# A change to a kernel

A Trainium2 kernel in Tile for eight cores. Each change is traced through the code before it is run; then its result is given, and at the end why.

## The inputs

From the reference program:

~~~python
kernel_name = 'mk_cond_resid_d2_seqx_r2_fb6e60'
~~~

The reference program's inputs, by name, type and shape, before any split over the cores:

~~~text
x: bfloat16 [8, 512, 512]
cond_1024: bfloat16 [8, 512]
L0_cond_Wx: bfloat16 [512, 2048]
L0_cond_Wh: bfloat16 [512, 2048]
L0_cond_b: bfloat16 [2048]
L1_cond_conv_b: bfloat16 [512]
L1_cond_Wp: bfloat16 [512, 128]
L1_cond_bp: bfloat16 [128]
L1_cond_Ws: bfloat16 [512, 64]
L1_cond_bs: bfloat16 [64]
L1_cond_A_log: bfloat16 [64]
L1_cond_dt_log: bfloat16 [64]
L1_cond_Wo: bfloat16 [64, 512]
L1_cond_bo: bfloat16 [512]
~~~

## The kernel

This version passes the check below.

~~~python
import ml_dtypes
import numpy as np
import concourse.bass as bass
from concourse import mybir
from concourse.libnrt import (
    PhysicalAddress,
    get_dma_mask_from_physical,
    logical_to_physical_core_id,
)
BF = mybir.dt.bfloat16
F16 = mybir.dt.float16
F32 = mybir.dt.float32
AF = mybir.ActivationFunctionType
ALU = mybir.AluOpType
ET = mybir.EngineType
P = 128
B, T, D, H = 8, 512, 512, 512
L = 11
NC = -(-T // L)
TP = NC * L
K = 8
KT = D // P
J0 = 4
ROUNDS = 3
S0 = 2
SW = NC + S0 + 1
NW = NC + 1
QW = [sum(1 for c in range(NC) if c * L + j < T) for j in range(L)]
QO = [sum(QW[:j]) for j in range(L)]
CQ = [0, 12, 24, 35, 47]
SEGS = [(0, 6, 47), (6, 11, 46)]
PE_A = ("x1 x0 x3 x2 X1 X0 k21 k22 k20 k00 k02 k12 k32 k30 k11 k10 k13 k31 k01 k33 k03 k23 "
        "O21 O31 O11 O01 O20 O10 O00 O30")
ACT_A = "s2 t2 s0 t0 s1 t1 t3 s3 o1 c2 o0 c0 c1 c3"
DVE_A = "p2 p0 s2 p1 s0 p3 s1 s3 h2 h0 h1 h3"
PE_F = ("x3 x2 x1 k20 k21 k22 O21 k02 k00 k10 k12 k30 k33 k32 O31 O11 k01 O01 k23 k31 k11 k13 O10 O30 O00 k03 O20 "
        "c0 c2 c1 c3")
ACT_F = "t2 s2 s0 t0 t1 s1 t3 s3 c2 o1 o0 c0 c1 c3"
DVE_F = "b0 a1 p2 s2 p0 a0 p1 s0 p3 s1 h2 s3 h0 h1 h3"
ORDER_A, ORDER_F = (PE_A, ACT_A, DVE_A), (PE_F, ACT_F, DVE_F)
H_F = [int(o[1]) for o in DVE_F.split() if o[0] == "h"]
NPAIR = [2, 1, 1, 1, 1, 1, 1]
TOL = 2.0 ** -7
def input_shard_spec():
    return {"x": (("core_a", "core_b", "hbm"), None, None)}
def kernel(tc, ins, outs):
    nc = tc.nc
    out = outs[0]
    x = ins["x"]
    pid = nc.gpsimd.partition_id()
    with tc.sbuf_pool(name="w", bufs=1) as wp, tc.sbuf_pool(name="s", bufs=2) as sp, \
            tc.psum_pool(name="ps", bufs=1) as pp:
        def sb(shape, dt, name):
            return wp.tile(shape, dt, name=name)
        def ps(shape, dt, tag):
            return pp.tile(shape, dt, name=tag)
        ident = sb([P, P], BF, "ident")
        ident_d = nc.inline_tensor(np.eye(P).astype(ml_dtypes.bfloat16), name="ident_tab")
        nc.sync.dma_start(out=ident[:], in_=ident_d[:])
        warm = sb([P, 512], BF, "warm")
        nc.vector.memset(warm[:], 0.0)
        xn = sb([P, 4, D], BF, "xn")
        xr = x[0].rearrange("(i p) d -> p i d", p=P)
        for i in range(0, 4, 2):
            nc.sync.dma_start(out=xn[:, i:i + 2], in_=xr[:, i:i + 2])
        Wx = sb([P, KT, 4 * H], BF, "Wx")
        Wh = sb([P, KT, 4 * H], BF, "Wh")
        wxr = ins["L0_cond_Wx"].rearrange("(k p) n -> p k n", p=P)
        whr = ins["L0_cond_Wh"].rearrange("(k p) n -> p k n", p=P)
        rows = sb([16, P], BF, "rows")
        rows5 = sb([5, P], BF, "rows5")
        rows64 = sb([2, 64], BF, "rows64")
        bsr = sb([1, 64], BF, "bsr")
        condr = sb([8, D], BF, "condr")
        for lo, hi in ((0, 1), (1, 2), (2, 4)):
            nc.sync.dma_start(out=Wx[:, :, lo * H:hi * H], in_=wxr[:, :, lo * H:hi * H])
        nc.scalar.dma_start(out=rows[:], in_=ins["L0_cond_b"].rearrange("(r p) -> r p", p=P))
        nc.scalar.dma_start(out=rows64[0:1, :], in_=ins["L1_cond_A_log"].rearrange("(r p) -> r p", p=64))
        nc.scalar.dma_start(out=rows64[1:2, :], in_=ins["L1_cond_dt_log"].rearrange("(r p) -> r p", p=64))
        nc.sync.dma_start(out=condr[:], in_=ins["cond_1024"][:, :])
        nc.sync.dma_start(out=rows5[0:4, :], in_=ins["L1_cond_conv_b"].rearrange("(r p) -> r p", p=P))
        nc.sync.dma_start(out=rows5[4:5, :], in_=ins["L1_cond_bp"].rearrange("(r p) -> r p", p=P))
        nc.sync.dma_start(out=bsr[:], in_=ins["L1_cond_bs"].rearrange("(r p) -> r p", p=64))
        for lo, hi in ((0, 2), (2, 4)):
            nc.sync.dma_start(out=Wh[:, lo:hi, :], in_=whr[:, lo:hi, :])
        Wp = sb([P, KT, P], BF, "Wp")
        nc.sync.dma_start(out=Wp[:], in_=ins["L1_cond_Wp"].rearrange("(k p) n -> p k n", p=P))
        Ws = sb([P, KT, P], BF, "Ws")
        nc.gpsimd.memset(Ws[:], 0.0)
        nc.sync.dma_start(out=Ws[:, :, 0:64], in_=ins["L1_cond_Ws"].rearrange("(k p) n -> p k n", p=P))
        Wo = sb([65, D], BF, "Wo")
        nc.sync.dma_start(out=Wo[0:64, :], in_=ins["L1_cond_Wo"][:, :])
        nc.sync.dma_start(out=Wo[64:65, :], in_=ins["L1_cond_bo"].rearrange("(r p) -> r p", r=1))
        def spin(n, tag):
            pw = ps([P, 512], F32, tag)
            for _ in range(n):
                nc.tensor.matmul(pw[:], lhsT=warm[:, 0:P], rhs=warm[:], start=True, stop=True)
        Hs = [[sb([P, SW], F16, f"h{g}_{p}") for p in range(2)] for g in range(KT)]
        GC = [sb([P, 2, SW], F16, f"gc{g}") for g in range(KT)]
        x1 = [sb([P, L, NW], BF, f"x1_{g}") for g in range(KT)]
        x1t = [sb([P, NC, L], BF, f"x1t_{g}") for g in range(KT)]
        for g in range(KT):
            nc.gpsimd.memset(GC[g][:], 0.0)
        xT = sb([P, KT, NC, L], BF, "xT")
        xTf = xT[:].rearrange("p k c j -> p k (c j)")
        nc.gpsimd.memset(xTf[:, :, T:TP], 0.0)
        scr = sb([P, 2], F32, "scr")
        cols = sb([P, 16], F32, "cols")
        bpc = sb([P, 1], F32, "bpc")
        c64 = sb([64, 3], F32, "c64")
        cbT = sb([P, KT], BF, "cbT")
        condT = sb([P, KT, 8], F32, "condT")
        sps = sb([64, 2], F32, "sps")
        def transpose_x():
            nc.scalar.activation(scr[:, 0:1], warm[:, 0:1], AF.Softplus)
            spin(7, "g3")
            for i in range(4):
                px = ps([P, KT, P], BF, f"g{i}")
                for k in range(KT):
                    nc.tensor.transpose(px[:, k, :], xn[:, i, k * P:(k + 1) * P], ident[:])
                if i % 2:
                    nc.scalar.copy(xTf[:, :, i * P:(i + 1) * P], px[:])
                else:
                    nc.vector.tensor_copy(xTf[:, :, i * P:(i + 1) * P], px[:])
            spin(4, "u")
        def small_a():
            p6 = ps([64, 4], BF, "g1")
            nc.tensor.transpose(p6[:, 0:2], rows64[:], ident[0:2, 0:2])
            nc.vector.tensor_copy(c64[:, 0:2], p6[:, 0:2])
            nc.scalar.activation(sps[:], c64[:, 0:2], AF.Softplus)
            nc.scalar.activation(scr[0:64, 0:1], sps[:, 0:1], AF.Sigmoid)
            pt = ps([P, 16], BF, "g0")
            nc.tensor.transpose(pt[:], rows[:], ident[0:16, 0:16])
            nc.vector.tensor_copy(cols[:], pt[:])
        def small_b():
            pc = ps([P, KT, 8], BF, "g2")
            for k in range(KT):
                nc.tensor.transpose(pc[:, k, :], condr[:, k * P:(k + 1) * P], ident[0:8, 0:8])
            nc.vector.tensor_copy(condT[:], pc[:])
            for g in range(KT):
                for p in range(2):
                    nc.gpsimd.tensor_copy(Hs[g][p][:, 1:2], condT[:, g, bass.ds(pid, 1)])
            p5 = ps([P, 6], BF, "g3")
            nc.tensor.transpose(p5[:, 0:5], rows5[:], ident[0:5, 0:5])
            nc.vector.tensor_copy(cbT[:], p5[:, 0:4])
            nc.vector.tensor_copy(bpc[:], p5[:, 4:5])
            pbs = ps([64, 2], BF, "g1")
            nc.tensor.transpose(pbs[:, 0:1], bsr[:], ident[0:1, 0:1])
            nc.vector.tensor_copy(c64[:, 2:3], pbs[:, 0:1])
        dec1 = sb([64, 1], F32, "dec1")
        decay = sb([64, P], F32, "decay")
        def params():
            nc.gpsimd.tensor_mul(dec1[:], sps[:, 0:1], sps[:, 1:2])
            nc.gpsimd.tensor_scalar(dec1[:], dec1[:], -1.0, 1.0, ALU.mult, ALU.add)
            nc.gpsimd.memset(decay[:], 1.0)
            nc.gpsimd.tensor_scalar_mul(decay[:], decay[:], dec1[:])
        xw = sb([P, L, 4 * KT, NC], BF, "xw")
        XB = ["proj", "u", "o0", "o1"]
        def slot(g, gate):
            return 12 + g if gate == 2 else 3 * g + min(gate, 2)
        def xproj(po, m, j0, j1, start):
            g, gate = m % 4, m // 4
            for k in range(KT):
                nc.tensor.matmul(po, lhsT=Wx[:, k, gate * H + g * P:gate * H + (g + 1) * P],
                                 rhs=xT[:, k, :, j0:j1], start=start and k == 0, stop=(k == KT - 1),
                                 skip_group_check=True)
        def xevac(po, m, j0, j1):
            g, gate = m % 4, m // 4
            bias = cols[:, gate * 4 + g:gate * 4 + g + 1]
            dst = xw[:, j0:j1, slot(g, gate), :]
            src = po.rearrange("p c j -> p j c")
            if m % 2:
                nc.vector.tensor_scalar_add(dst, src, bias)
            else:
                nc.scalar.activation(dst, src, AF.Identity, bias=bias)
        manual = tc.manual_schedule(engines={ET.PE, ET.Activation, ET.DVE})
        manual.__enter__()
        transpose_x()
        small_a()
        for m in range(16):
            px = ps([P, NC, L - J0], F32, XB[m % 4])
            xproj(px[:], m, J0, L, True)
            xevac(px[:], m, J0, L)
            if m == 11:
                small_b()
                params()
        manual.__exit__(None, None, None)
        Wc = sb([P, KT, K, P], BF, "Wc")
        def fold(k, tap):
            nc.gpsimd.tensor_scalar_mul(Wc[:, k, tap, :], Wp[:, k, :], condT[:, k, tap:tap + 1])
        steps = [(0, j) for j in range(J0, L)] + [(r, j) for r in range(1, ROUNDS) for j in range(L)]
        pproj = pu = None
        def conv(j, k):
            for tap in range(K):
                jo = j + K - 1 - tap
                sh = jo // L
                jo %= L
                w = QW[jo]
                nc.tensor.matmul(pproj[:, QO[jo] + sh:QO[jo] + w], lhsT=Wc[:, k, tap, :],
                                 rhs=x1[k][:, j, 0:w - sh],
                                 start=conv.first and tap == 0, stop=(j == L - 1 and conv.n == KT - 1 and tap == K - 1),
                                 skip_group_check=True)
            nc.tensor.matmul(pu[:, QO[j]:QO[j] + QW[j]], lhsT=Ws[:, k, :], rhs=x1[k][:, j, 0:QW[j]],
                             start=conv.first, stop=(j == L - 1 and conv.n == KT - 1),
                             skip_group_check=True)
            conv.first = False
            conv.n = (conv.n + 1) % KT
        conv.first = True
        conv.n = 0
        pairs = [0, 2, 4, 6, 12, 14, 8, 10]
        ones = sb([P, 1], BF, "ones")
        nc.gpsimd.memset(ones[:], 1.0)
        signs = sb([P, 4, P], BF, "signs")
        for k, f in enumerate((1.0, 0.5, -1.0, -0.5)):
            nc.gpsimd.tensor_scalar_mul(signs[:, k, :], ident[:], f)
        okf = sb([P, 2], BF, "okf")
        mx = sb([P, 2], F32, "mx")
        oki = sb([1, 1], mybir.dt.int32, "oki")
        okn = sb([1, 1], F32, "okn")
        okr = sb([1, 16], F32, "okr")
        nc.gpsimd.memset(okr[:], 0.0)
        ends = sb([P, 2, KT, NC], F16, "ends")
        def end(cur, w, g):
            return (GC[g][:, 1] if w else Hs[g][cur])[:, S0:S0 + NC - 1]
        def residual(pd, cur, w):
            for n, g in enumerate(H_F):
                nc.tensor.matmul(pd[:, g], lhsT=signs[:, 2 + w, :], rhs=ends[:, w, g, 0:NC - 1],
                                 start=n == 0, stop=False, skip_group_check=True)
                nc.tensor.matmul(pd[:, g], lhsT=signs[:, w, :], rhs=end(cur, w, g),
                                 start=False, stop=n == KT - 1, skip_group_check=True)
        def step(cur, j, first, last, npair, order):
            pe, act, dve = order
            off = S0 - 1 if j == 0 else S0
            if first:
                gp = [xw[:, j, 3 * g:3 * g + 3] for g in range(KT)]
                op_ = [xw[:, j, 12 + 2 * o:14 + 2 * o] for o in range(2)]
            else:
                gp = [ps([P, 3, NC], F32, f"g{g}")[:] for g in range(KT)]
                op_ = [ps([P, 2, NC], F32, f"o{o}")[:] for o in range(2)]
            fresh = {("x", g) for g in range(KT)} | {("X", o) for o in range(2)}
            left = {t + str(g): KT for t in "kO" for g in range(KT)}
            for op in pe.split():
                a = int(op[1])
                if op[0] in "xX" and not first:
                    dst = (gp[a] if op[0] == "x" else op_[a]).rearrange("p a c -> p (a c)")
                    lo, n = (3 * a, 3) if op[0] == "x" else (12 + 2 * a, 2)
                    nc.tensor.matmul(dst, lhsT=ident[:], rhs=xw[:, j, lo:lo + n].rearrange("p a c -> p (a c)"),
                                     start=True, stop=False, skip_group_check=True)
                    fresh.discard((op[0], a))
                elif op[0] in "kO" and not first:
                    b = int(op[2])
                    left[op[0] + op[2]] -= 1
                    if op[0] == "k":
                        blocks = [(gp[b][:, i], gate, b) for i, gate in enumerate((0, 1, 3))]
                    else:
                        blocks = [(op_[b][:, i], 2, 2 * b + i) for i in range(2)]
                    for dst, gate, g in blocks:
                        key = ("x" if op[0] == "k" else "X", b)
                        nc.tensor.matmul(dst, lhsT=Wh[:, a, gate * H + g * P:gate * H + (g + 1) * P],
                                         rhs=Hs[a][1 - cur][:, off:off + NC],
                                         start=key in fresh, stop=left[op[0] + op[2]] == 0, skip_group_check=True)
                        fresh.discard(key)
                elif op[0] == "c" and last and j > 0:
                    conv(j - 1, a)
            late = []
            for _ in range(npair):
                m = pairs.pop(0)
                po = ps([P, 2, NC, J0], F32, XB[len(pairs) % 2])
                for i in range(2):
                    xproj(po[:, i], m + i, 0, J0, i == 0)
                late += [(po[:, i], m + i) for i in range(2)]
            gt, og, ab, tcn = {}, {}, {}, {}
            lag = []
            def add(eng, g):
                eng.tensor_add(x1[g][:, j, 0:NC], xT[:, g, :, j], Hs[g][cur][:, S0:S0 + NC])
            act, dve = act.split(), [op for op in dve.split() if not first or op[0] not in "ab"]
            done = set()
            added = {op[1] for op in dve if op[0] == "b"}, {op[1] for op in dve if op[0] == "a"}
            def wait(op):
                if op[0] == "c":
                    return "s" + op[1] not in done
                return op[1] in added[op[0] == "o"] and ("a" if op[0] == "o" else "b") + op[1] not in done
            while act or dve:
                while act and not wait(act[0]):
                    op = act.pop(0)
                    g = int(op[1])
                    if op[0] == "s":
                        gt[g] = sp.tile([P, 2, NW], F16, name=f"gt{g}")
                        nc.scalar.activation(gt[g][:, :, 0:NC], gp[g][:, 0:2], AF.Sigmoid)
                    elif op[0] == "t":
                        nc.scalar.activation(GC[g][:, 0, off:off + NC], gp[g][:, 2], AF.Tanh)
                    elif op[0] == "o":
                        og[g] = sp.tile([P, 2, NW], F16, name=f"og{g}")
                        nc.scalar.activation(og[g][:, :, 0:NC], op_[g], AF.Sigmoid)
                    else:
                        tcn[g] = sp.tile([P, NW], F16, name=f"tc{g}")
                        nc.scalar.activation(tcn[g][:, 0:NC], GC[g][:, 1, S0:S0 + NC], AF.Tanh)
                    done.add("a" + op)
                while dve:
                    op = dve[0]
                    g = int(op[1])
                    if op[0] in "ab":
                        n, lo = (3, 3 * g) if op[0] == "b" else (2, 12 + 2 * g)
                        t = sp.tile([P, n, NW], F32, name=f"pre{op}")
                        src = gp if op[0] == "b" else op_
                        nc.vector.tensor_add(t[:, :, 0:NC], src[g], xw[:, j, lo:lo + n])
                        src[g] = t[:, :, 0:NC]
                        done.add(op)
                        dve.pop(0)
                        continue
                    need = {"p": {"as" + op[1], "at" + op[1]}, "s": set(),
                            "h": {"ac" + op[1], f"ao{g // 2}"}}[op[0]]
                    if not need <= done:
                        break
                    dve.pop(0)
                    if op[0] == "p":
                        ab[g] = sp.tile([P, 2, NW], F16, name=f"ab{g}")
                        nc.vector.tensor_mul(ab[g][:, :, 0:NC], gt[g][:, :, 0:NC], GC[g][:, :, off:off + NC])
                    elif op[0] == "s":
                        nc.vector.tensor_add(GC[g][:, 1, S0:S0 + NC], ab[g][:, 0, 0:NC], ab[g][:, 1, 0:NC])
                        done.add(op)
                    else:
                        nc.vector.tensor_mul(Hs[g][cur][:, S0:S0 + NC], og[g // 2][:, g % 2, 0:NC], tcn[g][:, 0:NC])
                        if last and (j < L - 1 or g == H_F[0]):
                            add(nc.gpsimd, g)
                        elif last:
                            for q in lag:
                                add(nc.vector, q)
                            lag[:] = [g]
            for g in lag:
                add(nc.vector, g)
            for po, m in late:
                xevac(po, m, 0, J0)
            if last:
                for g in H_F:
                    nc.gpsimd.tensor_copy(x1t[g][:, :, j], x1[g][:, j, 0:NC])
        folds = [(k, tap) for k in range(KT) for tap in range(K)]
        mine = [sb([P, D], BF, f"mine{i}") for i in range(4)]
        every = [sb([P, B, D], BF, f"every{i}") for i in range(4)]
        Bt = sb([64, TP], BF, "Bt")
        Ct = sb([64, TP], BF, "Ct")
        v = sb([64, TP], BF, "v")
        st = sb([64, T], F32, "st")
        y = sb([65, T], BF, "y")
        nc.gpsimd.memset(y[64:65], 1.0)
        pbias = sb([P, 1], F32, "pbias")
        def ssm(cur, check):
            def tmaj(t, j0, j1, w):
                return t[:].rearrange("p (c j) -> p j c", j=L)[:, j0:j1, 0:w]
            def qmaj(t, lo, hi, j0, j1, w):
                return t[lo:hi, QO[j0]:QO[j0] + (j1 - j0) * w].rearrange("p (j c) -> p j c", c=w)
            def vout(j0, j1, w):
                nc.vector.scalar_tensor_tensor(tmaj(v, j0, j1, w), qmaj(pu, 0, 64, j0, j1, w), c64[:, 2:3],
                                               tmaj(Bt, j0, j1, w), ALU.add, ALU.mult)
            def spb(j0, j1, w):
                nc.scalar.activation(tmaj(Bt, j0, j1, w), qmaj(pproj, 0, 64, j0, j1, w), AF.Softplus, bias=pbias[0:64])
            def tanhc(i):
                c0, c1 = CQ[i], CQ[i + 1]
                for j0, j1, w in SEGS:
                    hi = min(c1, w)
                    nc.scalar.activation(tmaj(Ct, j0, j1, hi)[:, :, c0:], qmaj(pproj, 64, 128, j0, j1, w)[:, :, c0:hi],
                                         AF.Tanh, bias=pbias[64:128])
            def scan(i):
                s = slice(i * P, (i + 1) * P)
                nc.vector.tensor_tensor_scan(st[:, s], decay[:], v[:, s], 0.0 if i == 0 else st[:, i * P - 1:i * P],
                                             ALU.mult, ALU.add)
            def yout(i):
                s = slice(i * P, (i + 1) * P)
                nc.vector.scalar_tensor_tensor(y[0:64, s], st[:, s], sps[:, 1:2], Ct[:, s], ALU.mult, ALU.mult)
                nc.tensor.matmul(po[i][:], lhsT=y[:, s], rhs=Wo[:], start=False, stop=True, skip_group_check=True)
            def evac(i):
                if i % 2:
                    nc.vector.tensor_copy(mine[i][:], po[i][:])
                else:
                    nc.scalar.copy(mine[i][:], po[i][:])
            nc.scalar.activation(scr[:, 1:2], warm[:, 0:1], AF.Softplus)
            if check:
                pd = [ps([P, KT, NC - 1], F32, f"o{w}") for w in range(2)]
                residual(pd[1], cur, 1)
                nc.vector.tensor_reduce(mx[:, 1:2], pd[1][:], mybir.AxisListType.XY, ALU.max, apply_absolute_value=True)
            for n, k in enumerate(H_F):
                if check and n == KT - 2:
                    residual(pd[0], cur, 0)
                conv(L - 1, k)
            if check:
                nc.vector.tensor_reduce(mx[:, 0:1], pd[0][:], mybir.AxisListType.XY, ALU.max, apply_absolute_value=True)
                nc.vector.tensor_scalar(okf[:], mx[:], TOL, None, ALU.is_le)
            for seg in SEGS:
                spb(*seg)
                vout(*seg)
            po = [ps([P, D], F32, f"g{i}") for i in range(4)]
            for i in range(4):
                for k in H_F:
                    nc.tensor.matmul(po[i][:, k * P:(k + 1) * P],
                                     lhsT=x1t[k][:].rearrange("p c j -> p (c j)")[:, i * P:(i + 1) * P],
                                     rhs=ident[:], start=(k == H_F[0]), stop=False, skip_group_check=True)
                if check and i == 0:
                    pok = ps([1, 2], F32, "o1")
                    nc.tensor.matmul(pok[:], lhsT=ones[:], rhs=okf[:], start=True, stop=True)
                    nc.vector.tensor_copy(okr[:, 0:2], pok[:])
            if check:
                spin(4, "o0")
            scan(0)
            scan(1)
            tanhc(0)
            yout(0)
            scan(2)
            tanhc(1)
            yout(1)
            scan(3)
            evac(0)
            tanhc(2)
            yout(2)
            evac(1)
            tanhc(3)
            yout(3)
            evac(2)
            evac(3)
        with tc.manual_schedule(engines={ET.PE, ET.Activation, ET.DVE}):
            for n, (r, j) in enumerate(steps):
                last = r == ROUNDS - 1
                if last and j == 0:
                    pproj = ps([P, T], F32, "proj")
                    pu = ps([P, T], F32, "u")
                step(n % 2, j, n == 0, last, NPAIR[n] if n < len(NPAIR) else 0,
                     ORDER_F if n and not r or last and j > 0 else ORDER_A)
                if r == ROUNDS - 2 and j == L - 1:
                    for w in (1, 0):
                        for g in range(KT):
                            nc.gpsimd.tensor_copy(ends[:, w, g, 0:NC - 1], end(n % 2, w, g))
                if r == 0 and not pairs or r == 1:
                    for _ in range(4):
                        if folds:
                            fold(*folds.pop(0))
                if r == 1 and j == 0:
                    pb = ps([P, 1], F32, "proj")
                    for k in range(KT):
                        nc.tensor.matmul(pb[:], lhsT=Wp[:, k, :], rhs=cbT[:, k:k + 1],
                                         start=(k == 0), stop=(k == KT - 1))
                    nc.vector.tensor_add(pbias[:], pb[:], bpc[:])
            ssm(n % 2, True)
        flags = sb([1, B, 16], F32, "flags")
        manual = tc.manual_schedule(engines={ET.SP, ET.DVE})
        manual.__enter__()
        with tc.collective(replica_groups=[list(range(8))], shared_outs=[e[:] for e in every] + [flags[:]],
                           sems=5) as cc:
            cc.remote_dma_broadcast_einops(flags[:], okr[:], remote_sem=cc.sems[4], repeat="R p f -> S p R f")
            cc.wait_inc(cc.sems[4], 16, acquire=[flags[:]])
            nc.vector.tensor_reduce(okn[:], flags[:], mybir.AxisListType.XY, ALU.add)
            nc.vector.tensor_copy(oki[:], okn[:])
            for arm in tc.SwitchCoreId([ET.Pool, ET.SP], n=128):
                rank = arm.logical % 8
                base = arm.logical - rank
                phys = [logical_to_physical_core_id(base + r, arm.node_id_4, trn_type="TRN2") for r in range(8)]
                if rank:
                    pa = PhysicalAddress.from_phys(phys[0], node_id=arm.node_id_4)
                    for i in range(4):
                        cc.remote_dma(every[i][:, rank, :], mine[i][:], remote_sem=cc.sems[i],
                                      pid=pa.pnc, routing_id=pa.rid,
                                      dma_engine_mask=get_dma_mask_from_physical(phys[rank], phys[0]))
                else:
                    cc.wait_entry_barrier(synchronizes=[e[:] for e in every])
                    total = sum(bin(get_dma_mask_from_physical(phys[r], phys[0])).count("1") for r in range(1, 8))
                    for i in range(4):
                        nc.sync.dma_start(out=out[0, i * P:(i + 1) * P, :], in_=mine[i][:])
                    for i in range(4):
                        cc.wait_inc(cc.sems[i], total, acquire=[every[i][:]])
                        nc.sync.dma_start(out=out[1:B, i * P:(i + 1) * P, :].rearrange("b p d -> p b d"),
                                          in_=every[i][:, 1:B, :])
        ok = nc.values_load(oki[:], min_val=0, max_val=2 * B * P)
        manual.__exit__(None, None, None)
        with tc.If(ok < 2 * B * P):
            with tc.For_i(0, NC):
                for j in range(L):
                    step((j + 1) % 2, j, False, False, 0, ORDER_A)
                for g in range(KT):
                    nc.vector.tensor_copy(Hs[g][0][:, S0:S0 + NC], Hs[g][1][:, S0:S0 + NC])
            conv.first = True
            for j in range(L):
                step((j + 1) % 2, j, False, True, 0, ORDER_F)
            ssm(1, False)
            with tc.collective(replica_groups=[list(range(8))], shared_outs=[e[:] for e in every], sems=4) as cc:
                for i in range(4):
                    cc.remote_dma_broadcast_einops(every[i][:], mine[i][:], remote_sem=cc.sems[i],
                                                   repeat="R p d -> S p R d")
                for i in range(4):
                    cc.wait_inc(cc.sems[i], 16, acquire=[every[i][:]])
            for i in range(4):
                nc.scalar.dma_start(out=out[:, i * P:(i + 1) * P, :].rearrange("b p d -> p b d"), in_=every[i][:])
~~~

## The check

Each version is built for the chip and then run in the instruction-level simulator with its race detector on. The run must end, and the outputs must be finite and agree with the reference within bounds. A version can fail by a data race, a semaphore race, a deadlock, NaN or inf, wrong values, a read of memory that it has not written, or a refusal by the build. The simulator fills memory that was never written with NaN and refuses most reads of bytes that still belong to an earlier tile. Tile gives a tile its slot at its first write; tiles of one tag take their slots in the order in which the code first writes them, while other ready work may be reordered; a deadlock over slots is found when the kernel is built.

## Change 1, to the kernel above

~~~diff
--- before.py
+++ after.py
@@ -33,8 +33,7 @@
         "O21 O31 O11 O01 O20 O10 O00 O30")
 ACT_A = "s2 t2 s0 t0 s1 t1 t3 s3 o1 c2 o0 c0 c1 c3"
 DVE_A = "p2 p0 s2 p1 s0 p3 s1 s3 h2 h0 h1 h3"
-PE_F = ("x3 x2 x1 k20 k21 k22 O21 k02 k00 k10 k12 k30 k33 k32 O31 O11 k01 O01 k23 k31 k11 k13 O10 O30 O00 k03 O20 "
-        "c0 c2 c1 c3")
+PE_F = ("x3 x2 x1 k20 k21 k22 O21 k02 k00 k10 k12 k30 k33 k32 O31 O11 k01 O01 k23 k31 k11 k13 O10 O30 O00 k03 O20")
 ACT_F = "t2 s2 s0 t0 t1 s1 t3 s3 c2 o1 o0 c0 c1 c3"
 DVE_F = "b0 a1 p2 s2 p0 a0 p1 s0 p3 s1 h2 s3 h0 h1 h3"
 ORDER_A, ORDER_F = (PE_A, ACT_A, DVE_A), (PE_F, ACT_F, DVE_F)
@@ -190,21 +189,29 @@
             nc.gpsimd.tensor_scalar_mul(Wc[:, k, tap, :], Wp[:, k, :], condT[:, k, tap:tap + 1])
         steps = [(0, j) for j in range(J0, L)] + [(r, j) for r in range(1, ROUNDS) for j in range(L)]
         pproj = pu = None
-        def conv(j, k):
-            for tap in range(K):
-                jo = j + K - 1 - tap
-                sh = jo // L
-                jo %= L
+        def conv(j, k, n=1):
+            def mm(po, lhsT, jo, sh, ji, m):
                 w = QW[jo]
-                nc.tensor.matmul(pproj[:, QO[jo] + sh:QO[jo] + w], lhsT=Wc[:, k, tap, :],
-                                 rhs=x1[k][:, j, 0:w - sh],
-                                 start=conv.first and tap == 0, stop=(j == L - 1 and conv.n == KT - 1 and tap == K - 1),
+                nc.tensor.matmul(po[:, QO[jo]:QO[jo] + m * w].rearrange("p (j c) -> p j c", c=w)[:, :, sh:], lhsT=lhsT,
+                                 rhs=x1[k][:, ji:ji + m, 0:w - sh], start=mm.first, stop=mm.last,
                                  skip_group_check=True)
-            nc.tensor.matmul(pu[:, QO[j]:QO[j] + QW[j]], lhsT=Ws[:, k, :], rhs=x1[k][:, j, 0:QW[j]],
-                             start=conv.first, stop=(j == L - 1 and conv.n == KT - 1),
-                             skip_group_check=True)
+                mm.first = False
+            mm.last = False
+            for po, taps in ((pproj, [(K - 1 - tap, Wc[:, k, tap, :]) for tap in range(K)]), (pu, [(0, Ws[:, k, :])])):
+                mm.first = conv.first
+                for a, lhsT in taps:
+                    outs_ = [((j + i + a) % L, (j + i + a) // L, j + i) for i in range(n)]
+                    last = j + n == L and conv.n == KT - 1 and a == 0
+                    if n == 2 and outs_[0][1] == outs_[1][1] and QW[outs_[0][0]] == QW[outs_[1][0]]:
+                        mm.last = last
+                        mm(po, lhsT, *outs_[0], 2)
+                    else:
+                        for o in outs_:
+                            mm.last = last and o is outs_[-1]
+                            mm(po, lhsT, *o, 1)
             conv.first = False
-            conv.n = (conv.n + 1) % KT
+            if j + n == L:
+                conv.n = (conv.n + 1) % KT
         conv.first = True
         conv.n = 0
         pairs = [0, 2, 4, 6, 12, 14, 8, 10]
@@ -239,6 +246,13 @@
                 op_ = [ps([P, 2, NC], F32, f"o{o}")[:] for o in range(2)]
             fresh = {("x", g) for g in range(KT)} | {("X", o) for o in range(2)}
             left = {t + str(g): KT for t in "kO" for g in range(KT)}
+            late = []
+            for _ in range(npair):
+                m = pairs.pop(0)
+                po = ps([P, 2, NC, J0], F32, XB[len(pairs) % 2])
+                late += [(po[:, i], m + i) for i in range(2)]
+            if late:
+                xproj(*late[0], 0, J0, True)
             for op in pe.split():
                 a = int(op[1])
                 if op[0] in "xX" and not first:
@@ -260,15 +274,11 @@
                                          rhs=Hs[a][1 - cur][:, off:off + NC],
                                          start=key in fresh, stop=left[op[0] + op[2]] == 0, skip_group_check=True)
                         fresh.discard(key)
-                elif op[0] == "c" and last and j > 0:
-                    conv(j - 1, a)
-            late = []
-            for _ in range(npair):
-                m = pairs.pop(0)
-                po = ps([P, 2, NC, J0], F32, XB[len(pairs) % 2])
-                for i in range(2):
-                    xproj(po[:, i], m + i, 0, J0, i == 0)
-                late += [(po[:, i], m + i) for i in range(2)]
+            for i, (po, m) in enumerate(late[1:]):
+                xproj(po, m, 0, J0, i % 2 == 1)
+            if last and j > 1:
+                for k in H_F if j == L - 1 else H_F[2:] if j % 2 else H_F[:2]:
+                    conv(j - 2 - j % 2, k, 2)
             gt, og, ab, tcn = {}, {}, {}, {}
             lag = []
             def add(eng, g):
@@ -368,6 +378,9 @@
                 s = slice(i * P, (i + 1) * P)
                 nc.vector.scalar_tensor_tensor(y[0:64, s], st[:, s], sps[:, 1:2], Ct[:, s], ALU.mult, ALU.mult)
                 nc.tensor.matmul(po[i][:], lhsT=y[:, s], rhs=Wo[:], start=False, stop=True, skip_group_check=True)
+            def store(i):
+                if check:
+                    nc.scalar.dma_start(out=out[0, i * P:(i + 1) * P, :], in_=mine[i][:])
             def evac(i):
                 if i % 2:
                     nc.vector.tensor_copy(mine[i][:], po[i][:])
@@ -410,12 +423,15 @@
             scan(3)
             evac(0)
             tanhc(2)
+            store(0)
             yout(2)
             evac(1)
             tanhc(3)
             yout(3)
             evac(2)
             evac(3)
+            for i in range(1, 4):
+                store(i)
         with tc.manual_schedule(engines={ET.PE, ET.Activation, ET.DVE}):
             for n, (r, j) in enumerate(steps):
                 last = r == ROUNDS - 1
@@ -423,7 +439,7 @@
                     pproj = ps([P, T], F32, "proj")
                     pu = ps([P, T], F32, "u")
                 step(n % 2, j, n == 0, last, NPAIR[n] if n < len(NPAIR) else 0,
-                     ORDER_F if n and not r or last and j > 0 else ORDER_A)
+                     ORDER_F if r == 0 and n or r == 1 and j == 0 or last and j > 1 else ORDER_A)
                 if r == ROUNDS - 2 and j == L - 1:
                     for w in (1, 0):
                         for g in range(KT):
@@ -462,8 +478,6 @@
                     cc.wait_entry_barrier(synchronizes=[e[:] for e in every])
                     total = sum(bin(get_dma_mask_from_physical(phys[r], phys[0])).count("1") for r in range(1, 8))
                     for i in range(4):
-                        nc.sync.dma_start(out=out[0, i * P:(i + 1) * P, :], in_=mine[i][:])
-                    for i in range(4):
                         cc.wait_inc(cc.sems[i], total, acquire=[every[i][:]])
                         nc.sync.dma_start(out=out[1:B, i * P:(i + 1) * P, :].rearrange("b p d -> p b d"),
                                           in_=every[i][:, 1:B, :])
~~~

### Trace

1. Hunks in order.
 - `PE_F` loses `c0 c2 c1 c3`.
 - `conv(j, k, n=1)` can cover two steps per matmul. It touches PSUM tags "proj" and "u", `x1`, `Wc` and `Ws`.
 - In `step`, the `late` tiles are made before the PE loop. The first `xproj` runs before it and the others after it. `conv` now runs after that, for `j > 1`.
 - `store(i)` adds an ACT-queue DMA from `mine[i]` to `out[0]`, called in `ssm` when `check` is true.
 - The choice between `ORDER_F` and `ORDER_A` changes for r=1 j=0 and for the last round's j=1.
 - The rank 0 arm loses its four sync DMAs to `out[0]`.

2. Does every x1 step reach the projection once for each k? `DVE_F` gives `H_F` = [2, 0, 1, 3]. The call is `conv(j - 2 - j % 2, k, 2)`.
 - j=2: base 0, k 2 and 0. j=3: base 0, k 1 and 3.
 - j=4 and 5: base 2. j=6 and 7: base 4. j=8 and 9: base 6.
 - j=10: base 8, all four k.
 - `ssm` then calls `conv(L - 1, k)` with n=1.
 Steps 0 to 10 are each covered once per k. The newest column read is 9, at j=10, and the gpsimd `add` of step 9 precedes it in the code.

3. Are the paired shapes right? T=512 and L=11 give NC=47, `QW` = 47 for j<6 and 46 for j≥6.
 - First trip, base 0, tap 0: a=7, `outs_` = (7,0,0),(8,0,1). Both widths are 46, so the output is `QO[7]` plus 92 columns viewed as [P,2,46], and rhs is `x1[k][:, 0:2, 0:46]`.
 - a=5 gives jo 5 and 6, widths 47 and 46. The `else` branch issues two matmuls.
 - Base 4, a=6: jo 10 (sh 0) and 0 (sh 1). The sh values differ, so two matmuls again.
 - Base 8, a=7: 15 and 16 give jo 4 and 5, sh 1. Output is [P,2,47] cut to [:, :, 1:], 46 wide, and rhs is 0:46.
 `x1` is [P,11,48] with 0:47 written, so no unwritten column is read. A pair is at most 94 columns within one 2 KiB bank. The destinations and shift match the removed formula `j + K - 1 - tap`.

4. Do the accumulation flags still hold? `mm.first = conv.first` is set afresh for `pproj` and for `pu`, and `mm` clears it after one matmul. Thus one start goes to each bank. At base 0, tap 0 writes jo 7 and 8; tap 1 (a=6) writes jo 6 and 7 in one instruction, where jo 7 has its bits set and jo 6 does not. The Trainium skill (PSUM) states that a matmul without `first_mm` adds where the bit is set and overwrites where it is clear, element by element. The mixed write gives the sum for 7 and a fresh value for 6. A shifted write to jo 0 occurs first at base 4, after a full unshifted write at base 0, so column 0 of each strip is not left stale.

5. Is stop reached? `conv.n` moves only when `j + n == L`: base 8 with n=2 gives 10, no; the four `ssm` calls give 11. On the fourth `conv.n` is 3, and a=0 sets `mm.last` for `pproj` and `pu`. It wraps to 0, so the slow path, which sets `conv.first = True`, starts in the same state.

6. Are the weights folded in time? `pairs` empties at n=6, adding 4 folds; round 1 offers 44 places for the remaining 28. All 32 precede the last round.

7. Does moving `late` break start flags or tag order? At n=0 the pops leave 7 and then 6 pairs: tags "u" and "proj". `late` holds four entries; entry 0 starts True, then `i % 2 == 1` gives False, True, False. Each bank starts once, before its second half. At n=1 the tag is "u" again, and its first matmul now stands at the front of PE's step. It waits for step 0's `xevac`, which stands earlier on ACT and DVE and depends only on step 0's PE work. That wait may cost time but cannot close a cycle. At n=6 the tag is "proj", evacuated before `pb` is written at r=1 j=0. In every later step `late` is empty and `if late:` guards the access. `xevac` still walks the list with the same `po` and `m`.

8. Can `pproj` or `pu` take a slot too late? Their first write moves from j=1 to j=2 of the last round. No other tile of "proj" or "u" is written after `pb` and the last `late` tile until then, so the slots are free.

9. Do the changed orders work? r=1 j=0 takes `ORDER_F`: no x0, X0 or X1 on PE; `b0`, `a1`, `a0` add `xw[:, 0, ...]` on DVE. Those blocks were written by `xevac` up to n=6. `fresh` still gives group 0's first k matmul its start. The ACT gate `wait` holds s0 and t0 until `b0`, and o1 until `a1`. In `DVE_F` `b0 a1` lead, so no head-of-queue cycle arises; p0 comes after `a0`, and `a0` has no need on ACT. Last round j=1 takes `ORDER_A`, which has all x and X and no a or b. Both lists have h in the order 2, 0, 1, 3, as `H_F` needs.

10. Is `store` ordered? `evac(0)` is an ACT copy, then `tanhc(2)`, then the DMA. Queue position alone would not be enough, but the DMA is traced as a reader of `mine[0]`, so Tile adds the completion wait. Stores 1 to 3 follow all evacs; `mine[1]` and `mine[3]` come from DVE across a tracked dependency. The source is SBUF [128,512] bf16 and the ACT queue accepts plain DMAs. Later remote DMAs only read `mine`. The fallback rewrites `mine` and `out` after tracked readers and writers.

11. Do other ranks now spoil `out`? Every core writes its row 0. Rank 0 holds its own batch there, as before, and its `out[1:B]` DMAs touch disjoint rows. Ranks 1 to 7 formerly wrote nothing on the fast path, and the fallback has every core write all of `out`, which fits an `out` per core. Whether the harness shares one buffer is not printed.

12. The removed sync DMAs carried no `wait_inc`; the entry barrier and four waits remain in the arm, so nothing loses its acquire.

13. Weighing: no certain fault was found. The riskiest new access is the paired accumulation in `pproj`, closed by the test on equal sh and `QW` together with the per-element written bits. The remaining doubt is the all-core store to `out[0]`. The forecast is a pass.

Verdict before the run: it passes the check (chance of passing: 83 in 100).

### Result

The version passed the check.

## Why change 1 passed

A near version read memory that it had not written, or went out of bounds:

~~~text
concourse.bass_interp.WorkerFailure: Worker process crashed during simulation: 1 (exit code 1), 2 (exit code 1), 3 (exit code 1), 4 (exit code 1), 5 (exit code 1), 6 (exit code 1), 7 (exit code 1), 8 (exit code 1)
Worker 1 raised RuntimeError: Attempt to read data for psum tensor proj_378 (id: 29) accessed memory that's potentially conflicting with
- proj_320 (line 55, id: 24)
(The other workers' errors are in this exception's `raised`, and on stderr.)
~~~

From that version to this one:

~~~diff
--- before.py
+++ after.py
@@ -275,6 +275,6 @@
                                          start=key in fresh, stop=left[op[0] + op[2]] == 0, skip_group_check=True)
                         fresh.discard(key)
-            for po, m in late[1:]:
-                xproj(po, m, 0, J0, False)
+            for i, (po, m) in enumerate(late[1:]):
+                xproj(po, m, 0, J0, i % 2 == 1)
             if last and j > 1:
                 for k in H_F if j == L - 1 else H_F[2:] if j % 2 else H_F[:2]:
~~~

The most delicate place is the start flag of the second pair at the first step. `NPAIR[0]` is 2, so `late` holds four entries over two PSUM tiles. The pops leave 7 and then 6 pairs, giving tags "u" and "proj". Entry 0 starts "u" through `xproj(*late[0], 0, J0, True)`. Entry 2 is the first write into the "proj" tile and needs its own start; `i % 2 == 1` gives False, True, False for entries 1 to 3.

The near version passed False to all of `late[1:]`, so entry 2's first matmul did not clear the bank's written bits. The deciding rule is the Trainium skill's (PSUM): without `first_mm` a matmul adds where the bit is set. The projections of the opening loop had used that bank: m = 0, 4, 8, 12 write 329 fp32 columns under `XB[0]`, and entry 2 covers the first 188. Adding means reading bytes of an earlier tile, and the message says just that: a read for `proj_378` conflicting with `proj_320`, likely the m = 12 tile. Steps n = 1 to 6 have one tile each, so only n = 0 separates the versions. Before the change, `xproj(po[:, i], m + i, 0, J0, i == 0)` gave every tile its start. On a chip (not run) the stale sums would be added, with no error.

The trace in hindsight. The forecast was right. Step 7 decided it: it ran n = 0 by hand, found four entries in `late`, and read the flags True, False, True, False, so each bank starts once. The near run shows that flag is needed. Recounted: pair widths and shifts in step 3, base and k in step 2, 28 folds left in step 6, `conv.n` in step 5. One detail in step 9 is false: `DVE_F` reads `b0 a1 p2 s2 p0 a0`, so p0 comes before `a0`, not after it. Its conclusion stands: p0 needs only s0 and t0, which `b0` frees and which stand ahead of o0 in `ACT_F`, so no cycle forms. Step 11 rested on an unprinted harness (whether `out` is one buffer per core); the pass settles that the check accepts the store from all cores.

To carry over. When a flattened list of matmuls spans several PSUM tiles, check at the trip with the most tiles that the first matmul into each tile carries its own start; a flag on the first list entry covers one bank only.
